# A change to a kernel

A Trainium2 kernel in Tile for eight cores. Each change is traced through the code before it is run; then its result is given, and at the end why.

## The inputs

From the reference program:

~~~python
kernel_name = 'mk_vit_tower_postln_d1_tok_img768_r4_e4a4e9'
~~~

The reference program's inputs, by name, type and shape, before any split over the cores:

~~~text
x: bfloat16 [128, 3, 224, 224]
L0_tok_W_map: bfloat16 [192, 768]
L0_tok_b_map: bfloat16 [192]
L0_tok_class_token: bfloat16 [1, 192]
L0_tok_ln_w: bfloat16 [197, 192]
L0_tok_ln_b: bfloat16 [197, 192]
L0_tok_Wq: bfloat16 [12, 16, 16]
L0_tok_bq: bfloat16 [12, 16]
L0_tok_Wk: bfloat16 [12, 16, 16]
L0_tok_bk: bfloat16 [12, 16]
L0_tok_Wv: bfloat16 [12, 16, 16]
L0_tok_bv: bfloat16 [12, 16]
L0_attn_W_qkv: bfloat16 [192, 576]
L0_attn_W_out: bfloat16 [192, 192]
L0_attn_b_out: bfloat16 [192]
L0_ffn_slots: bfloat16 [64, 192]
L0_ffn_scale: bfloat16 [64]
L0_ffn_fc1_weight: bfloat16 [64, 192, 768]
L0_ffn_fc1_bias: bfloat16 [64, 768]
L0_ffn_fc2_weight: bfloat16 [64, 768, 192]
L0_ffn_fc2_bias: bfloat16 [64, 192]
L0_ffn_norm_weight: bfloat16 [192]
~~~

## The kernel

This version passes the check below.

~~~python
import numpy as np
import concourse.bass as bass
from concourse import mybir
from concourse.masks import make_identity
from concourse.kernels.custom_comms.mesh import tile_mesh_allgather_device, tile_mesh_alltoall_device
AF = mybir.ActivationFunctionType
ALU = mybir.AluOpType
AX = mybir.AxisListType
BF = mybir.dt.bfloat16
F32 = mybir.dt.float32
NC = 8
S, SP, PH = 197, 200, 100
D, H, DH = 192, 12, 16
NI = 16
NS = 64
TSTART = 11
NB = 3
F = 768
GROUPS = [list(range(NC))]
MESH = ("core_a", "core_b", "hbm")
def input_shard_spec():
    return {
        "x": (MESH, None, None, None),
        "L0_ffn_fc1_weight": (MESH, None, None),
        "L0_ffn_fc1_bias": (MESH, None),
        "L0_ffn_fc2_weight": (MESH, None, None),
        "L0_ffn_fc2_bias": (MESH, None),
    }
def _pos():
    i = np.arange(S, dtype=np.float64)[:, None]
    j = np.arange(D, dtype=np.float64)[None, :]
    even = (np.arange(D) % 2 == 0)[None, :]
    t = np.where(even, np.sin(i / 10000.0 ** (j / D)), np.cos(i / 10000.0 ** ((j - 1.0) / D)))
    full = np.zeros((SP, D), np.float32)
    full[:S] = t
    return np.ascontiguousarray(full.reshape(2, PH, D).transpose(1, 0, 2)).reshape(PH, 2 * D)
def kernel(tc, ins, outs):
    nc = tc.nc
    out = outs[0]
    V, A, G, PE = nc.vector, nc.scalar, nc.gpsimd, nc.tensor
    PS = bass.MemoryType.PSUM
    import contextlib
    with contextlib.ExitStack() as es:
        cst = es.enter_context(tc.tile_pool(name="cst", bufs=1))
        per = es.enter_context(tc.tile_pool(name="per", bufs=1))
        sm = es.enter_context(tc.tile_pool(name="sm", bufs=8))
        wes = es.enter_context(contextlib.ExitStack())
        wk = wes.enter_context(tc.tile_pool(name="wk", bufs=2))
        psc = es.enter_context(tc.tile_pool(name="psc", bufs=4, space=PS))
        ptp = es.enter_context(tc.tile_pool(name="ptp", bufs=1, space=PS))
        pmm = es.enter_context(tc.tile_pool(name="pmm", bufs=3, space=PS))
        def tp_tile():
            return pmm.tile([128, 1024], BF, name="tp", tag="mm")
        def mm_tile():
            return pmm.tile([128, 512], F32, name="mm", tag="mm")
        idn = cst.tile([128, 128], BF, name="idn")
        make_identity(nc, idn[:])
        ones = cst.tile([128, 128], BF, name="ones")
        V.memset(ones[:], 1.0)
        onesf = cst.tile([128, 128], F32, name="onesf")
        V.memset(onesf[:], 1.0)
        mh = cst.tile([128, 8], F32, name="mh")
        V.memset(mh[:], -0.5)
        def rsq(ap, n, c):
            G.tensor_tensor(ap, ap, mh[0:n, 0:c], ALU.pow)
        p_idx = np.arange(96)
        np_me = ((p_idx // 16) % 2 == 0).astype(np.float32)
        consts = np.zeros((128, 2 + 96), np.float32)
        consts[:96, 0] = np_me
        consts[:96, 1] = 1 - np_me
        consts[:96, 2:98] = (p_idx[:, None] // 16 == p_idx[None, :] // 16)
        cdram = nc.inline_tensor(consts, name="cmask")
        cm = cst.tile([128, 98], F32, name="cm")
        nc.sync.dma_start(out=cm[:], in_=cdram[:])
        bdm = cm[0:96, 2:98]
        posd = nc.inline_tensor(_pos(), name="posemb")
        table = cst.tile([PH, 2, D], F32, name="table")
        nc.sync.dma_start(out=table[:], in_=posd[:].rearrange("p (j d) -> p j d", j=2))
        bm = cst.tile([PH, 2, D], BF, name="bm")
        V.memset(bm[:], 0.0)
        nc.scalar.dma_start(out=bm[0:PH, 0, :], in_=ins["L0_tok_b_map"][:].unsqueeze(0).to_broadcast([PH, D]))
        nc.scalar.dma_start(out=bm[0:97, 1, :], in_=ins["L0_tok_b_map"][:].unsqueeze(0).to_broadcast([97, D]))
        nc.scalar.dma_start(out=bm[0:1, 0, :], in_=ins["L0_tok_class_token"][:, :])
        V.tensor_tensor(table[:], table[:], bm[:], ALU.add)
        nwT = cst.tile([96, 2], BF, name="nwT")
        with nc.allow_non_contiguous_dma("norm weight"):
            nc.scalar.dma_start(out=nwT[:], in_=ins["L0_ffn_norm_weight"][:].rearrange("(a p) -> p a", a=2))
        nwf = cst.tile([96, 2], F32, name="nwf")
        V.tensor_copy(nwf[:], nwT[:])
        nw2 = cst.tile([96, 2], BF, name="nw2")
        V.tensor_tensor(nw2[:], nwf[:], nwf[:], ALU.mult)
        def load_sd(name):
            t = cst.tile([PH, 2, D], BF, name="sd_" + name)
            V.memset(t[:], 0.0)
            src = ins[name]
            nc.scalar.dma_start(out=t[0:100, 0, :], in_=src[0:100, :])
            nc.scalar.dma_start(out=t[0:97, 1, :], in_=src[100:197, :])
            return t
        lnw = load_sd("L0_tok_ln_w")
        lnb = load_sd("L0_tok_ln_b")
        wm = wk.tile([98, 2, F], BF, name="X", bufs=3)
        nc.sync.dma_start(out=wm[0:96], in_=ins["L0_tok_W_map"][:, :].rearrange("(h p) f -> p h f", p=96))
        wmT = cst.tile([128, 6, D], BF, name="wmT")
        for c in range(6):
            t = tp_tile()
            for h in range(2):
                PE.transpose(t[:, h * 96:(h + 1) * 96], wm[0:96, h, c * 128:(c + 1) * 128], idn[0:96, 0:96])
            V.tensor_copy(wmT[:, c, :], t[:, 0:D])
        def load_e(name):
            t = cst.tile([96, 2, 16], BF, name="e_" + name)
            nc.scalar.dma_start(out=t[:], in_=ins[name][:, :, :].rearrange("(a h) e d -> (h e) a d", a=2))
            return t
        wqe, wke, wve = load_e("L0_tok_Wq"), load_e("L0_tok_Wk"), load_e("L0_tok_Wv")
        bq = cst.tile([96, 2], BF, name="bq")
        with nc.allow_non_contiguous_dma("bias"):
            nc.scalar.dma_start(out=bq[:], in_=ins["L0_tok_bq"][:, :].rearrange("(a h) e -> (h e) a", a=2))
        a1 = cst.tile([97, 2, 96], BF, name="a1")
        wv1 = cst.tile([97, 2, 96], BF, name="wv1")
        bvrow = ins["L0_tok_bv"][:, :].rearrange("(a h) e -> a (h e)", a=2)
        for a in range(2):
            def bd(src, nm):
                t = cst.tile([96, 96], BF, name=f"bd_{nm}{a}")
                V.tensor_tensor(
                    t[:].rearrange("p (h d) -> p h d", d=16), bdm.rearrange("p (h d) -> p h d", d=16),
                    src[:, a, :].unsqueeze(1).to_broadcast([96, 6, 16]), ALU.mult)
                return t
            wqbd, wkbd, wvbd = bd(wqe, "q"), bd(wke, "k"), bd(wve, "v")
            m = mm_tile()
            PE.matmul(m[0:96, 0:96], wqbd[:], wkbd[:], start=True, stop=True)
            PE.matmul(m[0:1, 96:192], bq[:, a:a + 1], wkbd[:], start=True, stop=True)
            V.tensor_copy(a1[0:96, a, :], m[0:96, 0:96])
            brow = cst.tile([1, 96], BF, name=f"brow{a}")
            V.tensor_copy(brow[:], m[0:1, 96:192])
            nc.sync.dma_start(out=a1[96:97, a, :], in_=brow[:])
            t = tp_tile()
            PE.transpose(t[0:96, 0:96], wvbd[:], idn[0:96, 0:96])
            V.tensor_copy(wv1[0:96, a, :], t[0:96, 0:96])
            nc.scalar.dma_start(out=wv1[96:97, a, :], in_=bvrow[a:a + 1, :])
        wqkv = cst.tile([96, 2, 3 * D], BF, name="wqkv")
        nc.sync.dma_start(out=wqkv[:], in_=ins["L0_attn_W_qkv"][:, :].rearrange("(a p) f -> p a f", p=96))
        wout = cst.tile([97, 2, D], BF, name="wout")
        nc.scalar.dma_start(out=wout[96:97, 0, :], in_=ins["L0_attn_b_out"][:].unsqueeze(0))
        nc.sync.dma_start(out=wout[0:96], in_=ins["L0_attn_W_out"][:, :].rearrange("(a p) f -> p a f", p=96))
        sl = cst.tile([NS, D], BF, name="sl")
        nc.sync.dma_start(out=sl[:], in_=ins["L0_ffn_slots"][:, :])
        scl = cst.tile([NS, 1], BF, name="scl")
        with nc.allow_non_contiguous_dma("scale"):
            nc.scalar.dma_start(out=scl[:], in_=ins["L0_ffn_scale"][:].unsqueeze(1))
        ssq = cst.tile([NS, D], F32, name="ssq")
        ssum = cst.tile([NS, 1], F32, name="ssum")
        V.tensor_tensor(ssq[:], sl[:], sl[:], ALU.mult)
        V.reduce_sum(ssum[:], ssq[:], axis=AX.X)
        rsq(ssum[:], NS, 1)
        V.tensor_scalar(ssum[:], ssum[:], 1e5, None, ALU.min)
        V.tensor_tensor(ssum[:], ssum[:], scl[:], ALU.mult)
        sls = cst.tile([NS, D], BF, name="sls")
        V.tensor_scalar(sls[:], sl[:], ssum[:, 0:1], None, ALU.mult)
        slT = cst.tile([96, 2, NS], BF, name="slT")
        t = tp_tile()
        for a in range(2):
            PE.transpose(t[0:96, a * NS:(a + 1) * NS], sls[:, a * 96:(a + 1) * 96], idn[0:NS, 0:NS])
        V.tensor_tensor(slT[:], t[0:96, 0:2 * NS].rearrange("p (a s) -> p a s", a=2), nwf[:].unsqueeze(2).to_broadcast([96, 2, NS]), ALU.mult)
        def ring(n, shape, name, dt=BF, val=0.0, eng=None):
            res = []
            for b in range(n):
                t = per.tile(shape, dt, name=f"{name}{b}")
                (eng or G).memset(t[:], val)
                res.append(t)
            return res
        PW = H * SP + 28
        xTs = ring(2, [128, 6, 230], "xT")
        k1s = ring(NB, [97, 2, 256], "k1")
        vs = ring(NB, [128, 2, 2, H, 18], "v", val=1.0)
        pAs = ring(4, [128, PW], "pA", eng=V)
        pB1s = ring(2, [69, PW], "pB1", eng=V)
        pB2s = ring(2, [69, PW], "pB2", eng=V)
        hTs = ring(NB, [96, 2, 256], "hT")
        k2s = ring(2, [96, 2, 256], "k2")
        oTs = ring(2, [97, 2, 256], "oT")
        fTs = ring(2, [96, 2, 256], "fT")
        sqs = ring(2, [96, 2, 256], "sq")
        for b in range(NB):
            V.memset(k1s[b][96:97], 1.0)
        for b in range(2):
            V.memset(oTs[b][96:97], 1.0)
        rec = per.tile([PH, NI, 2, 24], F32, name="rec")
        h2 = per.tile([PH, NI, 2, 194], BF, name="h2")
        ec = per.tile([NS, NI, SP], BF, name="ec")
        ysend = per.tile([96, 8, 2, 8, NI], BF, name="ysend")
        yrecv = per.tile([97, 8, 2, 8, NI], BF, name="yrecv")
        G.memset(yrecv[:], 1.0)
        osend = per.tile([96, 8, 2, NI, 8], BF, name="osend")
        orecv = per.tile([96, 8, 2, NI, 8], BF, name="orecv")
        orr = per.tile([96, 2, NI, 8, 8], BF, name="orr")
        w1 = per.tile([97, 8, 2, F], BF, name="w1")
        w2 = per.tile([128, 8, 6, D], BF, name="w2")
        b2T = per.tile([96, 8, 2], BF, name="b2T")
        def load_expert():
            G.memset(w1[96:97, :, 1, :], 0.0)
            nc.scalar.dma_start(out=w1[96:97, :, 0, :], in_=ins["L0_ffn_fc1_bias"][:, :].unsqueeze(0))
            with nc.allow_non_contiguous_dma("bias"):
                for a in range(2):
                    nc.scalar.dma_start(out=b2T[:, :, a], in_=ins["L0_ffn_fc2_bias"][:, a * 96:(a + 1) * 96].rearrange("s p -> p s"))
            for s in range(8):
                nc.sync.dma_start(out=w1[0:96, s, :, :], in_=ins["L0_ffn_fc1_weight"][s].rearrange("(a p) f -> p a f", p=96))
                nc.sync.dma_start(out=w2[:, s, :, :], in_=ins["L0_ffn_fc2_weight"][s].rearrange("(k p) d -> p k d", p=128))
        xv = ins["x"][:, :, :, :].rearrange("n c h w -> n (c h w)").rearrange("n (j p k) -> n p j k", p=98, j=2)
        def transpose_sd(src, rows=PH):
            t = tp_tile()
            tv = t[0:96, 0:2 * SP].rearrange("p (a s) -> p a s", a=2)
            for a in range(2):
                for j in range(2):
                    PE.transpose(tv[:, a, j * PH:(j + 1) * PH], src[:, j, a * 96:(a + 1) * 96], idn[0:PH, 0:PH])
            return tv
        def scores(K, Q, pA, pB, qb):
            for (t0, tn, pt, q0) in ((0, 128, pA, 0), (128, 69, pB, qb)):
                nq = SP - q0
                pv = pt[:, 0:H * SP].rearrange("p (h s) -> p h s", h=H)
                for u in range(6):
                    sc = psc.tile([128, 512], F32, name="sc")
                    a, r = u // 3, u % 3
                    PE.matmul(sc[:, 0:2 * nq], K[32 * r:32 * r + 32, a, t0:t0 + 128],
                              Q[32 * r:32 * r + 32, a, :, q0:SP], start=True, stop=True)
                    A.activation(pv[0:tn, 2 * u:2 * u + 2, q0:SP], sc[0:tn, 0:2 * nq].rearrange("p (h s) -> p h s", h=2), AF.Exp, scale=0.25)
                    if qb and u % 2 == 1:
                        g = u // 2
                        w = pv[0:tn, 4 * g:4 * g + 4, q0:min(SP, q0 + 128)]
                        G.affine_select(out=w, in_=w, pattern=[[0, 4], [1, min(SP - q0, 128)]], compare_op=ALU.is_ge, fill=0.0, base=0, channel_multiplier=-1)
                    if u % 2 == 1:
                        yield
        def attend(pA, pB, v, layer, i):
            o = ptp.tile([128, 512], F32, name="pv")
            ov = o[:, 0:432].rearrange("p (j h e) -> p j h e", j=2, h=H)
            for j in range(2):
                for h in range(H):
                    c = h * SP + j * PH
                    PE.matmul(ov[:, j, h, 0:17], pA[:, c:c + 128], v[:, layer, 0, h, 0:17], start=True, stop=(layer == 1 and j == 0))
                    if layer == 0 or j == 1:
                        PE.matmul(ov[:, j, h, 0:17], pB[:, c:c + 128], v[0:69, layer, 1, h, 0:17], start=False, stop=True)
            rv = rec[:, i, layer, :].rearrange("p (j h) -> p j h", j=2)
            V.reciprocal(rv, ov[0:PH, :, :, 16])
            res = wk.tile([PH, 2, D], BF, name=f"msa{layer}", bufs=3)
            V.tensor_tensor(res[:].rearrange("p j (h e) -> p j h e", h=H), ov[0:PH, :, :, 0:16],
                            rv.unsqueeze(3).to_broadcast([PH, 2, H, 16]), ALU.mult)
            return res
        def maskq(m, name):
            qm = wk.tile([96, 2, 2, SP], BF, name=name, bufs=3)
            src = m[0:96, 0:2 * SP].rearrange("p (a s) -> p a s", a=2)
            V.tensor_scalar(qm[:, :, 0, :], src, cm[0:96, 0:1], None, ALU.mult)
            A.activation(qm[:, :, 1, :], src, AF.Copy, scale=cm[0:96, 1:2])
            return qm
        def image(i):
            xT, k1, v, hT = xTs[i % 2], k1s[i % NB], vs[i % NB], hTs[i % NB]
            pA, pA2, pB, pB2 = pAs[2 * i % 4], pAs[(2 * i + 1) % 4], pB1s[i % 2], pB2s[i % 2]
            k2, oT, fT, sq = k2s[i % 2], oTs[i % 2], fTs[i % 2], sqs[i % 2]
            X = wk.tile([98, 2, F], BF, name="X", bufs=3)
            nc.sync.dma_start(out=X[:], in_=xv[i])
            if i == 3:
                load_expert()
            for _ in range(4):
                yield
            for g in range(2):
                t = tp_tile()
                for c in range(3):
                    for j in range(2):
                        PE.transpose(t[:, c * 196 + j * 98:c * 196 + (j + 1) * 98], X[:, j, (3 * g + c) * 128:(3 * g + c + 1) * 128], idn[0:98, 0:98])
                V.tensor_copy(xT[:, 3 * g:3 * g + 3, 2:198], t[:, 0:588].rearrange("p (c s) -> p c s", c=3))
                yield
            m = mm_tile()
            for j in range(2):
                for c in range(6):
                    PE.matmul(m[:, j * D:(j + 1) * D], xT[:, c, 1 + j * PH:129 + j * PH], wmT[:, c, :], start=(c == 0), stop=(c == 5))
            tok = wk.tile([PH, 2, D], BF, name="tok", bufs=4)
            V.tensor_tensor(tok[:].rearrange("p j d -> p (j d)"), m[0:PH, 0:2 * D], table[:].rearrange("p j d -> p (j d)"), ALU.add)
            yield
            bs = sm.tile([PH, 6], F32, name="bs")
            V.bn_stats(bs[:], tok[:].rearrange("p j d -> p (j d)"))
            mv = sm.tile([PH, 2], F32, name="mv")
            V.bn_aggr(mv[:], bs[:])
            V.scalar_tensor_tensor(mv[:, 1:2], mv[:, 0:1], mv[:, 0:1], mv[:, 1:2], ALU.mult, ALU.add)
            yield
            ms = mm_tile()
            PE.matmul(ms[0:PH, 0:2], onesf[0:PH, 0:PH], mv[:], start=True, stop=True)
            st = sm.tile([PH, 2], F32, name="st")
            V.tensor_scalar(st[:], ms[0:PH, 0:2], 384.0 / (S * D), None, ALU.mult)
            rs = sm.tile([PH, 1], F32, name="rs")
            V.scalar_tensor_tensor(rs[:], st[:, 0:1], st[:, 0:1], st[:, 1:2], ALU.mult, ALU.subtract)
            V.tensor_scalar(rs[:], rs[:], -1.0, 1e-5, ALU.mult, ALU.add)
            rsq(rs[:], PH, 1)
            yield
            yield
            xh = wk.tile([PH, 2, D], BF, name="xh", bufs=3)
            V.tensor_scalar(xh[:], tok[:], st[:, 0:1], rs[:, 0:1], ALU.subtract, ALU.mult)
            G.tensor_tensor(xh[:], xh[:], lnw[:], ALU.mult)
            yield
            G.tensor_tensor(xh[:], xh[:], lnb[:], ALU.add)
            yield
            yield
            tv = transpose_sd(xh)
            V.tensor_copy(k1[0:96, :, 0:SP], tv)
            yield
            m = mm_tile()
            for a in range(2):
                PE.matmul(m[0:96, a * SP:(a + 1) * SP], a1[:, a, :], k1[:, a, 0:SP], start=True, stop=True)
            q1 = maskq(m, "q1")
            yield
            m = mm_tile()
            for ab in range(2):
                for a in range(2):
                    PE.matmul(m[:, ab * D + a * 96:ab * D + (a + 1) * 96], k1[:, a, ab * 128:ab * 128 + 128], wv1[:, a, :], start=True, stop=True)
            A.activation(v[:, 0, :, :, 0:16], m[:, 0:2 * D].rearrange("p (b h e) -> p b h e", b=2, h=H), AF.Copy)
            yield
            yield from scores(k1, q1, pA, pB, 0)
            yield
            msa = attend(pA, pB, v, 0, i)
            h1 = wk.tile([PH, 2, D], BF, name="h1", bufs=3)
            G.tensor_tensor(h1[:], tok[:], msa[:], ALU.add)
            yield
            yield
            tv = transpose_sd(h1)
            V.tensor_copy(hT[:, :, 0:SP], tv)
            yield
            for w in range(2):
                m = mm_tile()
                for a in range(2):
                    for k in range(2):
                        c = w * D + a * 96
                        PE.matmul(m[:, a * SP:(a + 1) * SP], wqkv[:, k, c:c + 128], hT[:, k, 0:SP], start=(k == 0), stop=(k == 1))
                if w == 0:
                    q2 = maskq(m, "q2")
                else:
                    V.tensor_copy(k2[:, :, 0:SP], m[0:96, 0:2 * SP].rearrange("p (a s) -> p a s", a=2))
                yield
            m = mm_tile()
            for ab in range(2):
                for a in range(2):
                    PE.matmul(m[:, ab * D:(ab + 1) * D], hT[:, a, ab * 128:ab * 128 + 128], wqkv[:, a, 2 * D:3 * D], start=(a == 0), stop=(a == 1))
            V.tensor_copy(v[:, 1, :, :, 0:16], m[:, 0:2 * D].rearrange("p (b h e) -> p b h e", b=2, h=H))
            yield from scores(k2, q2, pA2, pB2, 128)
            yield
            o2 = attend(pA2, pB2, v, 1, i)
            yield
            tv = transpose_sd(o2)
            V.tensor_copy(oT[0:96, :, 0:SP], tv)
            yield
            m = mm_tile()
            for j in range(2):
                for k in range(2):
                    r = 97 - k
                    PE.matmul(m[:, j * D:(j + 1) * D], oT[0:r, k, j:256:2], wout[0:r, k, :], start=(k == 0), stop=(k == 1))
                    if k == 0:
                        for a in range(2):
                            PE.matmul(m[:, j * D + a * 96:j * D + (a + 1) * 96], hT[:, a, j:256:2], idn[0:96, 0:96], start=False, stop=False)
            u = m[0:PH, 0:2 * D].rearrange("p (j d) -> p j d", j=2)
            yield
            bs = sm.tile([PH, 2, 6], F32, name="bs2")
            mv = sm.tile([PH, 2, 2], F32, name="mv2")
            for j in range(2):
                V.bn_stats(bs[:, j, :], u[:, j, :])
                V.bn_aggr(mv[:, j, :], bs[:, j, :])
            yield
            rs = sm.tile([PH, 2], F32, name="rs2")
            nb = sm.tile([PH, 2], F32, name="nb2")
            G.tensor_scalar(rs[:], mv[:, :, 1], 1e-5, None, ALU.add)
            rsq(rs[:], PH, 2)
            V.scalar_tensor_tensor(nb[:], mv[:, :, 0], -1.0, rs[:], ALU.mult, ALU.mult)
            for j in range(2):
                A.activation(h2[:, i, j, 0:D], u[:, j, :], AF.Identity, bias=nb[:, j:j + 1], scale=rs[:, j:j + 1])
            yield
            rr = sm.tile([PH, 2], F32, name="rr")
            ir = sm.tile([PH, 2], F32, name="ir")
            G.tensor_tensor(ir[:], rs[:], rs[:], ALU.mult)
            G.tensor_tensor(ir[:], ir[:], mv[:, :, 1], ALU.mult)
            G.tensor_scalar(ir[:], ir[:], 1e-5, None, ALU.add)
            G.tensor_tensor(rr[:], ir[:], mh[0:PH, 0:2], ALU.pow)
            G.tensor_tensor(h2[:, i, :, D], ir[:], rr[:], ALU.mult)
            yield
            yield
            tv = transpose_sd(h2[:, i])
            V.tensor_copy(fT[:, :, 0:SP], tv)
            G.tensor_tensor(sq[:, :, 0:SP], fT[:, :, 0:SP], fT[:, :, 0:SP], ALU.mult)
            yield
            yield
            m = mm_tile()
            for j in range(2):
                for k in range(2):
                    PE.matmul(m[:, j:1 + j], sq[:, k, j * PH:j * PH + 128], nw2[:, k:k + 1], start=(k == 0), stop=(k == 1))
            cc = sm.tile([PH, 2], F32, name="cc")
            V.tensor_tensor(cc[:], m[0:PH, 0:2], rr[:], ALU.mult)
            V.tensor_tensor(cc[:], cc[:], rr[:], ALU.mult)
            rsq(cc[:], PH, 2)
            yield
            yield
            V.scalar_tensor_tensor(cc[:], cc[:], 1e5, rr[:], ALU.min, ALU.mult)
            m = mm_tile()
            for j in range(2):
                for k in range(2):
                    PE.matmul(m[:, j * NS:(j + 1) * NS], fT[:, k, j * PH:j * PH + 128], slT[:, k, :], start=(k == 0), stop=(k == 1))
            ed = wk.tile([PH, 2, NS], BF, name="ed")
            for j in range(2):
                A.activation(ed[:, j, :], m[0:PH, j * NS:(j + 1) * NS], AF.Exp, scale=cc[:, j:j + 1])
            yield
            er = wk.tile([PH, 2, NS], BF, name="er")
            V.tensor_tensor(er[:], ed[:], rr[:].unsqueeze(2).to_broadcast([PH, 2, NS]), ALU.mult)
            t = tp_tile()
            for j in range(2):
                PE.transpose(t[0:NS, j * PH:(j + 1) * PH], ed[:, j, :], idn[0:PH, 0:PH])
            V.tensor_copy(ec[:, i, :], t[0:NS, 0:SP])
            yield
            m = mm_tile()
            for j in range(2):
                n = 99 - j
                PE.matmul(m[0:NS, 0:D + 1], er[0:n, j, :], h2[0:n, i, j, 0:D + 1], start=(j == 0), stop=(j == 1))
            yield
            yr = sm.tile([NS, 1], F32, name="yr")
            V.reciprocal(yr[:], m[0:NS, D:D + 1])
            ys = wk.tile([NS, D], BF, name="ys")
            A.activation(ys[:], m[0:NS, 0:D], AF.Copy, scale=yr[:, 0:1])
            yield
            t = tp_tile()
            for a in range(2):
                PE.transpose(t[0:96, a * NS:(a + 1) * NS], ys[:, a * 96:(a + 1) * 96], idn[0:NS, 0:NS])
            V.tensor_copy(ysend[:, :, :, :, i], t[0:96, 0:2 * NS].rearrange("p (a c s) -> p c a s", a=2, c=8))
        active, nxt, tick = [], 0, 0
        while nxt < NI or active:
            if nxt < NI and tick % TSTART == 0:
                active.append(image(nxt))
                nxt += 1
            for gtor in list(active):
                try:
                    next(gtor)
                except StopIteration:
                    active.remove(gtor)
            tick += 1
        wes.close()
        tl = es.enter_context(tc.tile_pool(name="tl", bufs=2))
        fl = "p c a s i -> p c (a s i)"
        tile_mesh_alltoall_device(tc, yrecv[0:96].rearrange(fl), ysend[:].rearrange(fl), replica_groups=GROUPS)
        for a in range(2):
            V.tensor_scalar(yrecv[0:96, :, a], yrecv[0:96, :, a], nwf[:, a:a + 1], None, ALU.mult)
        for s in range(8):
            hps = [psc.tile([128, 512], F32, name="sc"), psc.tile([128, 512], F32, name="sc")]
            for mt in range(6):
                for a in range(2):
                    kr = 97 if a == 0 else 96
                    PE.matmul(hps[mt // 3][:, mt % 3 * 128:(mt % 3 + 1) * 128], w1[0:kr, s, a, mt * 128:(mt + 1) * 128],
                              yrecv[0:kr, :, a, s, :], start=(a == 0), stop=(a == 1))
            hT = tl.tile([128, 6, 128], BF, name="ehT")
            for q in range(2):
                A.activation(hT[:, 3 * q:3 * q + 3].rearrange("p m i -> p (m i)"), hps[q][:, 0:384], AF.Gelu)
            m = mm_tile()
            for a in range(2):
                for k in range(6):
                    PE.matmul(m[0:96, a * 128:(a + 1) * 128], w2[:, s, k, a * 96:(a + 1) * 96], hT[:, k, :], start=(k == 0), stop=(k == 5))
            for a in range(2):
                V.tensor_scalar(osend[:, :, a, :, s], m[0:96, a * 128:(a + 1) * 128].rearrange("p (c i) -> p c i", c=8), b2T[:, s, a:a + 1], None, ALU.add)
        tile_mesh_alltoall_device(tc, orecv[:].rearrange("p c a i s -> p c (a i s)"), osend[:].rearrange("p c a i s -> p c (a i s)"), replica_groups=GROUPS)
        for a in range(2):
            V.tensor_copy(orr[:, a].rearrange("p i c s -> p c i s"), orecv[:, :, a])
        every = tl.tile([PH, 8, 2 * 2 * D], BF, name="every", bufs=1)
        ev = every[:].rearrange("p r (i j d) -> p r i (j d)", i=2, j=2)
        ou = out[:, :, :].rearrange("n s d -> n (s d)")
        fos = []
        for i in range(NI):
            if i % 2 == 0:
                fo = tl.tile([PH, 2, 2, D], BF, name='fo', bufs=3)
                fos.append(fo)
            t = tp_tile()
            for a in range(2):
                PE.transpose(t[0:NS, a * 96:(a + 1) * 96], orr[:, a, i].rearrange('p c s -> p (c s)'), idn[0:96, 0:96])
            ov = tl.tile([NS, D + 1], BF, name="ov")
            V.tensor_copy(ov[:, 0:D], t[0:NS, 0:D])
            V.memset(ov[:, D:D + 1], 1.0)
            m = mm_tile()
            mw = m[0:PH, 0:2 * (D + 1)].rearrange("p (j d) -> p j d", j=2)
            for j in range(2):
                PE.matmul(mw[:, j, :], ec[:, i, j * PH:(j + 1) * PH], ov[:], start=True, stop=True)
            rc = sm.tile([PH, 2], F32, name="rc")
            V.reciprocal(rc[:], mw[:, :, D])
            u = tl.tile([PH, 2, D], F32, name="u3")
            bs = sm.tile([PH, 2, 6], F32, name="bs3")
            mv = sm.tile([PH, 2, 2], F32, name="mv3")
            for j in range(2):
                V.scalar_tensor_tensor(u[:, j, :], mw[:, j, 0:D], rc[:, j:j + 1], h2[:, i, j, 0:D], ALU.mult, ALU.add)
                V.bn_stats(bs[:, j, :], u[:, j, :])
                V.bn_aggr(mv[:, j, :], bs[:, j, :])
            rs = sm.tile([PH, 2], F32, name="rs3")
            V.tensor_scalar(rs[:], mv[:, :, 1], 1e-5, None, ALU.add)
            rsq(rs[:], PH, 2)
            for j in range(2):
                V.tensor_scalar(fo[:, i % 2, j, :], u[:, j, :], mv[:, j, 0:1], rs[:, j:j + 1], ALU.subtract, ALU.mult)
            if i % 2 == 1:
                hh = i // 2
                tile_mesh_allgather_device(tc, every[:], fo[:].rearrange("p i j d -> p (i j d)"), "R P F -> S P R F", replica_groups=GROUPS)
                for r in range(8):
                    i0 = r * NI + hh * 2
                    nc.sync.dma_start(out=ou[i0:i0 + 2, 0:196 * D].rearrange("n (p e) -> p n e", p=98), in_=ev[0:98, r])
                    nc.scalar.dma_start(out=ou[i0:i0 + 2, 196 * D:197 * D].unsqueeze(0), in_=ev[98:99, r, :, 0:D])
~~~

## The check

Each version is built for the chip and then run in the instruction-level simulator with its race detector on. The run must end, and the outputs must be finite and agree with the reference within bounds. A version can fail by a data race, a semaphore race, a deadlock, NaN or inf, wrong values, a read of memory that it has not written, or a refusal by the build. The simulator fills memory that was never written with NaN and refuses most reads of bytes that still belong to an earlier tile. Tile gives a tile its slot at its first write; tiles of one tag take their slots in the order in which the code first writes them, while other ready work may be reordered; a deadlock over slots is found when the kernel is built.

## Change 1, to the kernel above

~~~diff
--- before.py
+++ after.py
@@ -13,7 +13,7 @@
 D, H, DH = 192, 12, 16
 NI = 16
 NS = 64
-TSTART = 11
+TSTART = 6
 NB = 3
 F = 768
 GROUPS = [list(range(NC))]
~~~

### Trace

1. One hunk: `TSTART = 11` becomes `TSTART = 6`. It is used only in `if nxt < NI and tick % TSTART == 0:`. No shape, pool, tag or bank changes; only the interleaving of the `image(i)` generators changes. Affected by order: the `per` rings (`% 2`, `% 4`, `% NB`), `wk` and `sm` tags, PSUM tags `mm`, `sc`, `pv`, and the point where `load_expert` runs.

2. Local ticks, counting yields. X load at 0; `xT` written at 4 and 5, read at 6 (`tok` written). `mv` 7, `st`/`rs` 8, `xh` 10 and 11, `k1` written 13, `q1` 14, `v` layer 0 at 15. Scores yield six times, 16 to 21; 22 is empty; attend 0 is 23. `hT` written 25, `q2` 26, `k2` 27, `v` layer 1 and first scores 28, scores through 33, attend 1 at 35, `oT` 36, output matmul 37, stats 38, `h2` 39, `rr` 40, `fT`/`sq` 42, `cc` 44, `ed` 46, `ec` 47, slot matmul 48, `ys` 49, `ysend` 50. An image takes 51 ticks, so up to nine are live instead of five.

3. Does a ring get rewritten in code order before an older image finishes reading? That would make Tile faithfully order the wrong thing. Two-deep rings now recur after 12 ticks. `xT`: read at 6, rewritten at 16. `k2`: last read 33, rewritten 39. `oT`: read 37, rewritten 48. `fT`: last read 46, rewritten 54. `sq`: read 44, rewritten 54. All later.

4. The probability buffers: `pAs[2 * i % 4]` gives image 0 slot 0, image 1 slot 2, image 2 slot 0, so the period is two images. Image 2 first writes slot 0 at 16+12=28; image 0 reads it at 23. `pA2`: rewritten 40, read 35. `pB1`: rewritten 31, read 23. `pB2`: rewritten 43, read 35. The margin is 5 to 8 ticks.

5. Three-deep rings recur after 18. `k1`: last read 21, rewritten 31. `v` layer 0: last read 23, rewritten 33; layer 1: last read 35, rewritten 46. `hT` has the longest life: written 25, last read at 37 by `hT[:, a, j:256:2]`; image i+3 writes at 43. Image 3 against image 0 and image 15 against image 12 give the same differences, since starts are evenly spaced from 0 to 90.

6. Do `wk` tags run out of slots? `tok` (4 bufs) lives 6 to 23; the fifth is written at 30. `q1` (3) lives 14 to 21, next need 32; `q2` 26 to 33, next 44. `xh` 10 to 13, `X` 0 to 5, `h1` 23 to 25, `msa1` 35 to 36. `ed`, `er`, `ys` (2) each live two adjacent ticks, against a recurrence of 12. `sm` has 8 slots per tag; its longest, `rr`, lives 40 to 47, against 48 ticks. Code order always leaves a slot whose readers stand earlier.

7. PSUM `mm` has 3 slots shared by `tp_tile` and `mm_tile`. Which tiles live across a yield? Only the output matmul (37 to 39) and the slot matmul (48 to 49). Modulo 6 their phases are 1 to 3 and 0 to 1. At phase 1 the older image (at 49) comes first in `active` and reads its tile before the younger image (at 37) opens its own. So one tile at most is held, and two slots serve the short ones. At spacing 11 both begin at phase 4, so two were held at once; the new pattern needs less. Between 37 and 39 come tiles from locals 25, 13, 26, 14 and 8, each drained in its own segment.

8. `ptp` has one slot: at one tick an image at 35 and another at 23 both call `attend`. Each finishes its reciprocal and multiply before the next generator runs, so the tiles follow each other. `sc` tiles are each drained by their own `A.activation`. Accumulation groups open and close within a segment, so no foreign `first_mm` enters a bank still accumulating; the Trainium skill's PSUM page makes that clearing bank-wide, and live tiles do not share a bank.

9. `load_expert` now runs at tick 18 rather than 33. It writes `w1`, `w2`, `b2T`, dedicated `per` tiles first read after the first all-to-all. `h2`, `ec`, `rec` and `ysend` are indexed by `i`, and the loop drains every generator before `wes.close()`. The collective tail is textually unchanged.

10. Nothing found breaks. The riskiest access is the `hT` rewrite at 43 after the read at 37, closed by `NB = 3` times 6 exceeding the 12-tick life. The tightest margin, five ticks on `pA`, also holds. The forecast is a pass, with slight doubt over the scheduler's slot handling under deeper overlap.

Verdict before the run: it passes the check (chance of passing: 90 in 100).

### Result

The version passed the check.

## Why change 1 passed

A near version deadlocked:

~~~text
concourse.bass_interp.DeadlockException: Deadlock detected!
Tile X_1265 (needed by I-1266, InstDMACopy from kernel.py::257) is waiting for a slot of tag 'X' (without tag= or offset=, a tile's tag is its name) of pool 'wk' (bufs=3); all of that tag's slots are held by X_1060, X_724, X_882.
Tile tok_880 (needed by I-881, InstTensorTensor from kernel.py::274) is waiting for a slot of tag 'tok' (without tag= or offset=, a tile's tag is its name) of pool 'wk' (bufs=4); all of that tag's slots are held by tok_464, tok_532, tok_618, tok_722.
If the tiles on a line above must be live at the same time, raise bufs= for their tag or give some of them another tag.
[cut]
~~~

From that version to this one:

~~~diff
--- before.py
+++ after.py
@@ -14,5 +14,5 @@
 NI = 16
 NS = 64
-TSTART = 3
+TSTART = 6
 NB = 3
 F = 768
~~~

The rule comes from the code and the message. A fifth `tok`, with `bufs=4`, can get a slot only once the first one's last reader is done, which is safe to count on if that reader stands earlier in code order.

Each `image` writes `tok` at local tick 6. Its last read is `G.tensor_tensor(h1[:], tok[:], msa[:], ALU.add)` at tick 23. With `TSTART = 3` the fifth image writes its `tok` at 6+12=18, ahead of that read. The message shows a later `tok` stuck for a slot: `tok_880`, needed by I-881, waits while `tok_464`, `tok_532`, `tok_618` and `tok_722` hold all four slots. The `X_1265` line is likely a consequence: an image's `X` lives only from tick 0 to 5, the fourth image's comes at tick 9, and `wm`, which shares the tag, is read before the first image, so alone it fits.

With `TSTART = 6` the fifth `tok` comes at 6+24=30, seven ticks after the read. At 11 it came at 50.

The persistent rings hold by the same arithmetic. `hT` is rewritten at 25+18=43, after its read at 37, and `pA` at 28, after 23. At spacing 3 `hT` would be rewritten at 34, before 37, a second fault that the near run never reached because the build stopped first.

The trace in hindsight. Step 6 decided it: `tok` lives 6 to 23 and the fifth is written at 30, the same count that fails at spacing 3, where it is 18. Steps 3 to 5 close the persistent rings, and their ticks recount correctly.

Step 7 is incomplete in one list: "Between 37 and 39 come tiles from locals 25, 13, 26, 14 and 8". Locals 50 and 44 also open a tile there, at phase 2. Both drain in their own segments, so the conclusion stands.

The doubt left in step 10 over slot handling is settled for the build and the simulator by the pass. A chip run was not run.

To carry over. When the start spacing of interleaved generators shrinks, compare, for each tag and each ring that gives an image one buffer, spacing times depth with the ticks from first write to last read (`pAs` gives two, so its period is two images). Tags that stay live longest for their depth, such as `tok` here, are likely to break first.
